# Two graph attention layers followed by a soft mixture of experts

A Trainium2 kernel in raw Bass, and a series of changes to it. Each change is traced through the code, then its result is given.

The kernel runs in phases, each an `nc.Block` in which every engine has its own program and semaphores carry every dependency between engines. `attend` is a software pipeline over `heads * NT` row tiles: sync loads `s_row` per head into two slots, gpsimd and scalar form the two parts of the scores, vector reduces the maximum, scalar takes the exponential, and the tensor engine transposes and multiplies. `rolled` issues the first and last steps as Python integers and the middle ones in a `Fori` of two steps per trip, with two-slot buffers indexed by `u` and `w`. `combine` walks 8 groups of `STEPS` = 4 steps: vector subtracts the maximum, scalar exponentiates into `p`, gpsimd accumulates `sums`, the tensor engine forms products and row sums, and scalar stores each `sum_row`. Each wait names a count that the producing instructions or DMAs must have reached.

## The inputs

The reference program's inputs, by name, type and shape:

~~~text
x: float32 [1250, 768]
src: int32 [41250]
dst: int32 [41250]
L0_gnn_W1: float32 [1024, 768]
L0_gnn_att_src1: float32 [8, 128]
L0_gnn_att_dst1: float32 [8, 128]
L0_gnn_b1: float32 [1024]
L0_gnn_W2: float32 [768, 1024]
L0_gnn_att_src2: float32 [1, 768]
L0_gnn_att_dst2: float32 [1, 768]
L0_gnn_b2: float32 [768]
L0_ffn_phi: float32 [4, 1024, 768]
L0_ffn_w1: float32 [4, 768, 384]
L0_ffn_b1: float32 [4, 384]
L0_ffn_w2: float32 [4, 384, 768]
L0_ffn_b2: float32 [4, 768]
~~~

## The kernel

This version passes the check below. Parts that the changes do not touch are left out, as marked.

~~~python
import numpy as np
import concourse.bass as bass
from concourse import mybir
F32 = mybir.dt.float32
F16 = mybir.dt.float16
I32 = mybir.dt.int32
ALU = mybir.AluOpType
ACT = mybir.ActivationFunctionType
AX_X = mybir.AxisListType.X
ds = bass.ds
P = 128
N = 1250
NT = -(-N // P)
NP = NT * P
E = 41250
ET = -(-E // P)
D = 768
KD = D // P
HEADS = 8
C1 = HEADS * P
KC = C1 // P
EXPERTS = 4
SLOTS = 1024
HID = 384
KH = HID // P
ST = EXPERTS * SLOTS // P
STE = SLOTS // P
HALF = N // 2
BANK = 512
CHUNKS = ((0, 512), (512, 512), (1024, N - 1024))
CHUNKS_PADDED = ((0, 512), (512, 512), (1024, NP - 1024))
NO_NODE = 4095
MASK = 1e30
S_NORM = 256.0
S_WEIGHT = 1024.0
S_ACT = 32.0
S_PROB = 4096.0
S_COMB = 1.0
def at_least(eng, sem, value):
    if not isinstance(value, int) or value > 0:
        eng.wait_ge(sem, value)
def split_product(eng, out, lhs, rhs, first, last):
# ... lines 43 to 45 left out
    return eng.matmul(out, ll, rh, start=False, stop=last, skip_group_check=True)
def rolled(eng, step, first, loop_from, loop_to, end):
    assert (loop_to - loop_from) % 2 == 0
    for k in range(first, loop_from):
        step(k, k % 2)
    with eng.Fori(0, (loop_to - loop_from) // 2) as pair:
        for n in range(2):
            step(2 * pair + (loop_from + n), (loop_from + n) % 2)
    for k in range(loop_to, end):
        step(k, k % 2)
# ... lines 56 to 66 left out
def build(nc, x, edges, w1n, w1t, att1, gb1, w2t, att2, gb2, phi, fw1, fb1, fw2, fb2, out):
    mem = Memory(nc)
    taken = []
    def sem(name):
        taken.append(nc.alloc_semaphore(name=name))
        return taken[-1]
# ... lines 73 to 78 left out
    scratch = {
        "a1": nc.dram_tensor("a1_rows", [HEADS * NT, P], F32).ap(),
        "a2": nc.dram_tensor("a2_rows", [NT, P], F32).ap(),
        "row_max": nc.dram_tensor("row_max_rows", [NT, P], F32).ap(),
        "logits": nc.dram_tensor("logits_t", [ST, P, N], F32).ap(),
        "x1": nc.dram_tensor("x1", [NP, D], F32).ap(),
# ... lines 85 to 154 left out
        def _(eng):
            eng.memset(ident[:, :], 0.0).then_inc(filled, 1)
            eng.memset(picks[:, :, :], 0.0).then_inc(filled, 1)
            eng.memset(one[:, :], 1.0).then_inc(made, 1)
            eng.memset(eps[:, :], 1e-5).then_inc(made, 1)
            eng.memset(zeros[:, :], 0.0).then_inc(made, 1)
            eng.iota(iota[:, :], [[1, NP]], base=0, channel_multiplier=0,
                     allow_small_or_imprecise_dtypes=True).then_inc(made, 1)
            eng.wait_ge(filled, 2)
            eng.affine_select(out=ident[:, :], in_=ident[:, :], compare_op=ALU.not_equal, fill=1.0,
                              base=0, pattern=[[-1, P]], channel_multiplier=1).then_inc(made, 1)
            eng.affine_select(out=picks[:, :, :], in_=picks[:, :, :], compare_op=ALU.not_equal,
                              fill=1.0, base=0, pattern=[[1, EXPERTS], [-1, EXPERTS]],
                              channel_multiplier=0).then_inc(made, 1)
            eng.wait_ge(made, 6)
    return {"ident": ident, "picks": picks, "one": one, "eps": eps, "iota": iota, "zeros": zeros}
def norm_and_turn(nc, mem, sem, const, name, rows, turned):
# ... lines 172 to 183 left out
    with nc.psum_tensor(f"{name}_ps", [P, 2, 2 * BANK], F32) as ps, nc.Block() as block:
        @block.sync
        def _(eng):
            for t in range(NT):
                eng.dma_start(xs[:, t, :], rows[t * P:(t + 1) * P, :]).then_inc(loaded[t], 16)
        @block.vector
        def _(eng):
# ... lines 191 to 203 left out
            def low(t, u):
                eng.wait_ge(hi_ready, t + 1)
                eng.tensor_tensor(lo[:, :, ds(t * P, P)],
                                  ps[:, u, 0:D].rearrange("p (k n) -> p k n", k=KD),
                                  hi[:, :, ds(t * P, P)], ALU.subtract).then_inc(lo_ready, 1)
            def norm(t, u):
                eng.tensor_scalar(normed[:, u, :], xs[:, t, :], mv[:, t, 0:1], rstd[:, t:t + 1],
# ... lines 211 to 219 left out
        def _(eng):
            eng.wait_ge(mean_ready, NT)
            eng.activation(dev[:, :], mv[:, :, 1], ACT.Sqrt, bias=const["eps"][:, 0:1])\
               .then_inc(dev_ready, 1)
            for t in range(NT):
                eng.wait_ge(turned_ready, t + 1)
                eng.activation(hi[:, :, ds(t * P, P)],
                               ps[:, t % 2, 0:D].rearrange("p (k n) -> p k n", k=KD),
                               ACT.Copy).then_inc(hi_ready, 1)
        @block.tensor
        def _(eng):
            for t in range(NT):
                eng.wait_ge(normed_ready, t + 1)
                if t >= 2:
                    eng.wait_ge(lo_ready, t - 1)
                for k in range(KD):
                    last = eng.transpose(ps[:, t % 2, k * P:(k + 1) * P],
                                         normed[:, t % 2, k * P:(k + 1) * P], const["ident"][:, :])
                last.then_inc(turned_ready, 1)
def node_products(nc, mem, sem, const, xt, w1n, w1t, att1, h, nad, a_rows):
# ... lines 240 to 253 left out
    with (
        nc.psum_tensor("np_h", [P, 2, 2 * BANK], F32) as hp,
        nc.psum_tensor("np_v", [P, BANK], F32) as vp,
        nc.psum_tensor("np_a", [P, BANK], F32) as ap,
        nc.psum_tensor("np_t", [P, BANK], F32) as tp,
        nc.Block() as block,
    ):
# ... lines 261 to 263 left out
        def _(eng):
            eng.dma_start(wn[:, :, :], w1n.rearrange("(h c) k -> c h k", c=P)).then_inc(in_wn, 16)
            eng.dma_start(att[:, :, :], att1).then_inc(in_att, 16)
            eng.dma_start(wf[:, :, :], w1t.rearrange("(k p) c -> p k c", p=P)).then_inc(in_wt, 16)
            eng.wait_ge(at_read, 1)
            eng.dma_start(a_rows, a_turned[:, :]).then_inc(stored, 16)
            eng.wait_ge(stored, 16)
        @block.tensor
        def _(eng):
# ... lines 273 to 279 left out
            eng.wait_ge(wt_lo, KD)
            def tile(t, u):
                at_least(eng, h_lo, t - 1)
                for k in range(KD):
                    for c in range(2):
                        cols = slice(c * BANK, (c + 1) * BANK)
                        last = split_product(eng, hp[:, u, cols],
                                             [q[:, k, ds(t * P, P)] for q in xt],
                                             [q[:, k, cols] for q in wt], k == 0, k == KD - 1)
                last.then_inc(h_done, 1)
# ... lines 290 to 295 left out
            with eng.Fori(0, NT) as t:
# ... lines 297 to 300 left out
                last.then_inc(a_done, 1)
            eng.wait_ge(a_read, 1)
            eng.transpose(tp[0:HEADS * NT, 0:P], a_src[:, :, :].rearrange("p h t -> p (h t)"),
                          const["ident"][:, :]).then_inc(at_done, 1)
        @block.scalar
        def _(eng):
            eng.wait_ge(v_done, 1)
            eng.activation(v[0][:, :, :], vv, ACT.Copy, scale=S_WEIGHT).then_inc(v_hi, 1)
            eng.wait_ge(in_wt, 16)
            for k in range(KD):
                eng.activation(wt[0][:, k, :], wf[:, k, :], ACT.Copy, scale=S_WEIGHT).then_inc(wt_hi, 1)
            with eng.Fori(0, NT // 2) as pair:
                for u in range(2):
                    t = 2 * pair + u
                    eng.wait_ge(h_done, t + 1)
                    eng.activation(h[0][:, ds(t, 1), :], hp[:, u, :], ACT.Copy, scale=to_act)\
                       .then_inc(h_hi, 1)
            eng.wait_ge(at_done, 1)
            eng.activation(a_turned[:, :], tp[0:HEADS * NT, 0:P], ACT.Copy).then_inc(at_read, 1)
        @block.vector
        def _(eng):
# ... lines 322 to 337 left out
            eng.tensor_scalar(a_src[:, :, :], av[:, :, 0:HEADS].rearrange("p t h -> p h t"),
                              un, None, ALU.mult).then_inc(a_read, 1)
            eng.tensor_scalar(nad[:, :].rearrange("p (h t) -> p h t", h=HEADS),
                              av[:, :, HEADS:].rearrange("p t h -> p h t"),
                              -0.8 * un, None, ALU.mult).then_inc(a_read, 1)
            eng.wait_ge(a_read, 2)
def count_edges(nc, mem, sem, const, edges, ln_c):
    RING = 4
# ... lines 346 to 370 left out
    with (
        nc.psum_tensor("ce_c", [P, 2, 3 * BANK], F32) as cp,
        nc.psum_tensor("ce_t", [P, BANK], F32) as tp,
        nc.Block() as block,
    ):
        @block.sync
        def _(eng):
            eng.dma_start(raw[:, :, :], edges).then_inc(loaded, 16)
# ... lines 379 to 389 left out
        def _(eng):
            eng.iota(up[:, :], [[1, ET]], base=1, channel_multiplier=0,
                     allow_small_or_imprecise_dtypes=True).then_inc(iotas, 1)
            eng.iota(down[:, :], [[-1, ET]], base=ET, channel_multiplier=0,
                     allow_small_or_imprecise_dtypes=True).then_inc(iotas, 1)
            eng.iota(tiles[:, :], [[1, NT]], base=0, channel_multiplier=0,
                     allow_small_or_imprecise_dtypes=True).then_inc(iotas, 1)
            eng.wait_ge(iotas, 3)
        @block.vector
        def _(eng):
# ... lines 400 to 441 left out
            def finish(j):
# ... lines 443 to 453 left out
                eng.scalar_tensor_tensor(ln_c[:, j, :], penalty[:, :], MASK, lns[:, :],
                                         ALU.mult, ALU.add).then_inc(out_ready, 1)
            for j, first, last, shift in spans(eng):
                with eng.Fori(first, last) as k:
# ... lines 458 to 469 left out
        def _(eng):
            for j in range(NT):
                eng.wait_ge(atleast1, j + 1)
                if j >= 1:
                    eng.wait_ge(out_ready, j)
                eng.activation(lns[:, :], counted[:, j % 2, :], ACT.Ln).then_inc(ln_ready, 1)
# ... lines 476 to 503 left out
def attend(nc, mem, sem, const, name, heads, width, ln_c, h, nad, a_rows, bias, turned=None,
           residual=None, stored=None):
    steps = heads * NT
    s_row = mem("s_row", [P, 2, NP], F32)
    relus = mem("relus", [P, 2, NP], F32)
    q = mem("q", [P, 2, NP], F32)
    pt = [mem(f"pt_{x}", [P, 2, NT, P], F16) for x in ("hi", "lo")]
    top = mem("top", [P, 2], F32)
    neg_top = mem("neg_top", [P, 2], F32)
    gate = mem("gate", [P, 2], F32)
    some_edge = mem("some_edge", [P, 4], F32)
    den = mem("den", [P, 4], F32)
    inv = mem("inv", [P, 2], F32)
    factor = mem("factor", [P, 2], F32)
    rows = mem("rows", [P, 2, width], F32)
    bias_all = mem("bias_all", [P, heads * width], F32)
    in_bias, bias_ready = sem(f"{name}_in_bias"), sem(f"{name}_bias")
    in_s = sem(f"{name}_in_s")
    relu_ready, base_ready, q_ready = sem(f"{name}_relu"), sem(f"{name}_base"), sem(f"{name}_q")
    edge_ready, neg_ready, p_ready = sem(f"{name}_edge"), sem(f"{name}_neg"), sem(f"{name}_p")
    pt_turned, hi_ready, lo_ready = sem(f"{name}_ptt"), sem(f"{name}_hi"), sem(f"{name}_lo")
    out_done, inv_ready, factor_ready = sem(f"{name}_out"), sem(f"{name}_inv"), sem(f"{name}_factor")
    rows_ready, rows_turned = sem(f"{name}_rows"), sem(f"{name}_rows_t")
    th_ready, tl_ready = sem(f"{name}_th"), sem(f"{name}_tl")
    in_x, sum_ready, saved = [sem(f"{name}_in_x{i}") for i in range(2)], sem(f"{name}_sum"), [
        sem(f"{name}_saved{i}") for i in range(2)]
    xs = mem("res", [P, 2, width], F32) if residual is not None else None
    out_scale = S_ACT if turned else 1.0
    with (
        nc.psum_tensor(f"{name}_pt", [P, 2, 3 * BANK], F32) as tp,
        nc.psum_tensor(f"{name}_o", [P, 2, BANK], F32) as op,
        nc.Block() as block,
    ):
        def run(eng, step):
            rolled(eng, step, -1, 5, steps - 1, steps + 3)
        def valid(k):
            return not isinstance(k, int) or 0 <= k < steps
        def head_tile(k):
            return k // NT, k % NT
        @block.sync
        def _(eng):
            eng.dma_start(bias_all[:, :], bias.to_broadcast([P, heads * width])).then_inc(in_bias, 16)
            def load_s(head, slot):
                at_least(eng, in_s, 16 * head)
                at_least(eng, relu_ready, (head - 1) * NT)
                at_least(eng, base_ready, (head - 1) * NT)
                eng.dma_start(s_row[:, slot, :].rearrange("p (t n) -> p t n", t=NT),
                              a_rows[ds(head * NT, NT), :].unsqueeze(0).to_broadcast([P, NT, P]))\
                   .then_inc(in_s, 16)
            for head in range(min(heads, 2)):
                load_s(head, head)
            if heads > 2:
                with eng.Fori(1, heads // 2) as pair:
                    for slot in range(2):
                        load_s(2 * pair + slot, slot)
            if residual is not None:
                def load_x(k):
                    eng.dma_start(xs[:, k % 2, :], residual[k * P:(k + 1) * P, :])\
                       .then_inc(in_x[k % 2], 16)
                load_x(0)
                load_x(1)
                for k in range(steps):
                    eng.wait_ge(rows_ready, k + 1)
                    eng.dma_start(stored[k * P:(k + 1) * P, :], rows[:, k % 2, :])\
                       .then_inc(saved[k % 2], 16)
                    if k + 2 < steps:
                        load_x(k + 2)
                for u in range(2):
                    eng.wait_ge(saved[u], 16 * (steps // 2))
        @block.gpsimd
        def _(eng):
            def step(k, u):
                if valid(k + 1):
                    w = (u + 1) % 2
                    head, j = head_tile(k + 1)
                    eng.wait_ge(in_s, 16 * (head + 1))
                    at_least(eng, pt_turned, k)
                    eng.tensor_tensor(q[:, w, :], s_row[:, ds(head % 2, 1), :],
                                      ln_c[:, ds(j, 1), :], ALU.add).then_inc(base_ready, 1)
            run(eng, step)
        @block.scalar
        def _(eng):
            eng.wait_ge(in_bias, 16)
            eng.activation(bias_all[:, :], bias_all[:, :], ACT.Copy, scale=out_scale)\
               .then_inc(bias_ready, 1)
            def step(k, u):
                w = (u + 1) % 2
                if valid(k + 1):
                    head, j = head_tile(k + 1)
                    eng.wait_ge(in_s, 16 * (head + 1))
                    at_least(eng, q_ready, k)
                    eng.activation(relus[:, w, :], s_row[:, ds(head % 2, 1), :], ACT.Relu,
                                   bias=nad[:, ds(k + 1, 1)], scale=-0.8).then_inc(relu_ready, 1)
                if valid(k):
                    eng.wait_ge(neg_ready, k + 1)
                    at_least(eng, factor_ready, k - 1)
                    eng.activation(q[:, u, :], q[:, u, :], ACT.Exp, bias=neg_top[:, u:u + 1],
                                   accum_out=den[:, u:u + 1]).then_inc(p_ready, 1)
                if turned and valid(k - 3):
                    head, j = head_tile(k - 3)
                    eng.wait_ge(rows_turned, k - 2)
                    eng.activation(turned[0][:, ds(head, 1), ds(j * P, P)],
                                   op[:, w, P:2 * P], ACT.Relu).then_inc(th_ready, 1)
                if valid(k - 1):
                    eng.wait_ge(pt_turned, k)
                    at_least(eng, out_done, k - 2)
                    eng.activation(pt[0][:, w, :, :].rearrange("p t n -> p (t n)"),
                                   tp[:, w, 0:NP], ACT.Copy, scale=S_PROB).then_inc(hi_ready, 1)
            run(eng, step)
        @block.vector
        def _(eng):
            eng.wait_ge(bias_ready, 1)
            def step(k, u):
                w = (u + 1) % 2
                if valid(k + 1):
                    eng.wait_ge(relu_ready, k + 2)
                    eng.wait_ge(base_ready, k + 2)
                    at_least(eng, edge_ready, k)
                    eng.memset(gate[:, w:w + 1], 0.0)
                    eng.tensor_tensor_reduce(q[:, w, :], relus[:, w, :], q[:, w, :], 1.0, -3e38,
                                             ALU.add, ALU.max, top[:, w:w + 1]).then_inc(q_ready, 1)
                    eng.wait_ge(q_ready, k + 2)
                    at_least(eng, p_ready, k)
                    eng.tensor_scalar(neg_top[:, w:w + 1], top[:, w:w + 1], -1.0, None, ALU.mult)\
                       .then_inc(neg_ready, 1)
                    at_least(eng, factor_ready, k)
                    eng.tensor_scalar(some_edge[:, w:w + 1], top[:, w:w + 1], -MASK / 2,
                                      1.0 / (S_PROB * S_ACT) * out_scale, ALU.is_gt, ALU.mult)\
                       .then_inc(edge_ready, 1)
                if turned and valid(k - 3):
                    head, j = head_tile(k - 3)
                    eng.wait_ge(th_ready, k - 2)
                    eng.scalar_tensor_tensor(turned[1][:, ds(head, 1), ds(j * P, P)],
                                             op[:, w, P:2 * P], 0.0,
                                             turned[0][:, ds(head, 1), ds(j * P, P)],
                                             ALU.max, ALU.subtract).then_inc(tl_ready, 1)
                if valid(k - 1):
                    eng.wait_ge(hi_ready, k)
                    eng.scalar_tensor_tensor(pt[1][:, w, :, :].rearrange("p t n -> p (t n)"),
                                             tp[:, w, 0:NP], S_PROB,
                                             pt[0][:, w, :, :].rearrange("p t n -> p (t n)"),
                                             ALU.mult, ALU.subtract).then_inc(lo_ready, 1)
                if valid(k - 2):
                    rows_out(k - 2, u)
                if valid(k):
                    eng.wait_ge(p_ready, k + 1)
                    eng.wait_ge(edge_ready, k + 1)
                    eng.reciprocal(inv[:, u:u + 1], den[:, u:u + 1]).then_inc(inv_ready, 1)
# ... lines 652 to 655 left out
            def rows_out(k, u):
# ... lines 657 to 664 left out
                else:
# ... lines 666 to 671 left out
                    eng.tensor_tensor(rows[:, u, :], xs[:, u, :], bias_all[:, :], ALU.add)\
                       .then_inc(sum_ready, 1)
                    eng.wait_ge(sum_ready, k + 1)
                    half = D // 2
                    eng.scalar_tensor_tensor(rows[:, u, :].rearrange("p (c n) -> p c n", c=2),
                                             op[:, :, 0:half], factor[:, u:u + 1],
                                             rows[:, u, :].rearrange("p (c n) -> p c n", c=2),
                                             ALU.mult, ALU.add).then_inc(rows_ready, 1)
            run(eng, step)
        @block.tensor
        def _(eng):
            def step(k, u):
                w = (u + 1) % 2
                if valid(k):
                    eng.wait_ge(p_ready, k + 1)
                    at_least(eng, lo_ready, k - 1)
                    for t in range(NT):
# ... lines 689 to 691 left out
                if valid(k - 1):
                    head, _ = head_tile(k - 1)
                    eng.wait_ge(lo_ready, k)
                    at_least(eng, tl_ready if turned else rows_ready, k - 2 if turned else k - 1)
                    for t in range(NT):
# ... lines 697 to 709 left out
def second_products(nc, mem, sem, const, h1t, w2t, att2, z, nad, a_rows):
    G = D // 2
# ... lines 712 to 722 left out
    with (
        nc.psum_tensor("sp_z", [P, 2, 2 * BANK], F32) as zp,
        nc.psum_tensor("sp_t", [P, BANK], F32) as tp,
        nc.Block() as block,
    ):
        def banks(u):
            return zp[:, u, :].rearrange("p (c n) -> p c n", c=2)[:, :, 0:G]
# ... lines 730 to 732 left out
        def _(eng):
            eng.dma_start(wf[:, :, :], w2t.rearrange("(k p) c -> p k c", p=P)).then_inc(in_wt, 16)
            eng.dma_start(att[:, :, :], att2.unsqueeze(0).to_broadcast([P, 2, D])).then_inc(in_att, 16)
            eng.wait_ge(at_read, 1)
            eng.dma_start(a_rows, a_turned[:, :]).then_inc(stored, 16)
            eng.wait_ge(stored, 16)
        @block.tensor
        def _(eng):
            eng.wait_ge(wt_lo, KC)
            def tile(t, u):
                at_least(eng, a_read, 2 * t - 2)
                for k in range(KC):
                    for c in range(2):
                        last = split_product(eng, zp[:, u, c * BANK:c * BANK + G],
                                             [q[:, k, ds(t * P, P)] for q in h1t],
                                             [q[:, k, c * G:(c + 1) * G] for q in wt],
                                             k == 0, k == KC - 1)
                last.then_inc(z_done, 1)
            rolled(eng, tile, 0, 2, NT, NT)
            eng.wait_ge(a_read, 2 * NT)
            eng.transpose(tp[0:NT, 0:P], a[:, 0, :], const["ident"][:, :]).then_inc(at_done, 1)
        @block.scalar
        def _(eng):
            eng.wait_ge(in_wt, 16)
            for k in range(KC):
                eng.activation(wt[0][:, k, :], wf[:, k, :], ACT.Copy, scale=S_WEIGHT).then_inc(wt_hi, 1)
            with eng.Fori(0, NT // 2) as pair:
                for u in range(2):
                    t = 2 * pair + u
                    eng.wait_ge(z_done, t + 1)
                    eng.activation(pairs(z[0], t), banks(u), ACT.Copy, scale=1.0 / S_WEIGHT)\
                       .then_inc(z_hi, 1)
            eng.wait_ge(at_done, 1)
            eng.activation(a_turned[:, :], tp[0:NT, 0:P], ACT.Copy).then_inc(at_read, 1)
        @block.vector
        def _(eng):
# ... lines 769 to 774 left out
            def tile(t, u):
                eng.wait_ge(z_hi, t + 1)
                eng.scalar_tensor_tensor(pairs(z[1], t), banks(u), 1.0 / S_WEIGHT, pairs(z[0], t),
                                         ALU.mult, ALU.subtract).then_inc(z_lo, 1)
                for n in range(2):
                    at_least(eng, a_read, 2 * t + n)
                    eng.tensor_tensor_reduce(junk[:, :, :], banks(u),
                                             att[:, n, :].rearrange("p (c m) -> p c m", c=2),
                                             un, 0.0, ALU.mult, ALU.add,
                                             a[:, n, t:t + 1]).then_inc(a_read, 1)
            for t in range(NT):
                tile(t, t % 2)
            eng.wait_ge(a_read, 2 * NT)
            eng.tensor_scalar(nad[:, :], a[:, 1, :], -0.8, None, ALU.mult).then_inc(nad_ready, 1)
            eng.wait_ge(nad_ready, 1)
            eng.wait_ge(z_lo, NT)
def expert_inputs(nc, mem, sem, x2t, fw1, xw):
    W = EXPERTS * HID
    wf = mem("wf", [P, KD, W], F32)
    wt = [mem(f"wt_{q}", [P, KD, W], F16) for q in ("hi", "lo")]
    in_w = [sem(f"ei_in{k}") for k in range(KD)]
    wt_hi, wt_lo, done, hi_ready, lo_ready = (
        sem("ei_wt_hi"), sem("ei_wt_lo"), sem("ei_done"), sem("ei_hi"), sem("ei_lo"))
    scale = S_ACT / (S_NORM * S_WEIGHT)
    with nc.psum_tensor("ei_ps", [P, 2, W], F32) as ps, nc.Block() as block:
        @block.sync
        def _(eng):
            for k in range(KD):
                eng.dma_start(wf[:, k, :], fw1[:, k, :]).then_inc(in_w[k], 16)
        @block.tensor
        def _(eng):
            def tile(t, u):
                at_least(eng, lo_ready, t - 1)
                for k in range(KD):
                    if isinstance(t, int) and t == 0:
                        eng.wait_ge(wt_lo, k + 1)
                    for c in range(W // BANK):
                        cols = slice(c * BANK, (c + 1) * BANK)
                        last = split_product(eng, ps[:, u, cols],
                                             [q[:, k, ds(t * P, P)] for q in x2t],
                                             [q[:, k, cols] for q in wt], k == 0, k == KD - 1)
                last.then_inc(done, 1)
            rolled(eng, tile, 0, 2, NT, NT)
        @block.scalar
        def _(eng):
            for k in range(KD):
                eng.wait_ge(in_w[k], 16)
                eng.activation(wt[0][:, k, :], wf[:, k, :], ACT.Copy, scale=S_WEIGHT).then_inc(wt_hi, 1)
            with eng.Fori(0, NT // 2) as pair:
                for u in range(2):
                    t = 2 * pair + u
                    eng.wait_ge(done, t + 1)
                    eng.activation(xw[0][:, ds(t, 1), :], ps[:, u, :], ACT.Copy, scale=scale)\
                       .then_inc(hi_ready, 1)
        @block.vector
        def _(eng):
            for k in range(KD):
                eng.wait_ge(wt_hi, k + 1)
                eng.scalar_tensor_tensor(wt[1][:, k, :], wf[:, k, :], S_WEIGHT, wt[0][:, k, :],
                                         ALU.mult, ALU.subtract).then_inc(wt_lo, 1)
            with eng.Fori(0, NT // 2) as pair:
                for u in range(2):
                    t = 2 * pair + u
                    eng.wait_ge(hi_ready, t + 1)
                    eng.scalar_tensor_tensor(xw[1][:, ds(t, 1), :], ps[:, u, :], scale,
                                             xw[0][:, ds(t, 1), :], ALU.mult, ALU.subtract)\
                       .then_inc(lo_ready, 1)
def dispatch(nc, mem, sem, const, x2t, xw, phi, fb1, running_max, hid, logits):
    phf = mem("phf", [P, 2, KD, P], F32)
# ... lines 844 to 863 left out
    with (
        nc.psum_tensor("di_l", [P, 3 * BANK], F32) as lp,
        nc.psum_tensor("di_t", [P, 3 * BANK], F32) as tp,
        nc.psum_tensor("di_h", [P, 2, BANK], F32) as hp,
        nc.Block() as block,
    ):
        def valid(s):
            return not isinstance(s, int) or 0 <= s < ST
# ... lines 872 to 874 left out
        def _(eng):
            eng.dma_start(bias[:, :], fb1.to_broadcast([P, EXPERTS * HID])).then_inc(in_bias, 16)
            def step(s, u):
                w = (u + 1) % 2
                if valid(s + 1):
                    at_least(eng, ph_lo, s)
                    eng.dma_start(phf[:, w, :, :], phi[ds(s + 1, 1), :, :, :]).then_inc(in_phi[w], 16)
                if valid(s):
                    eng.wait_ge(lg_ready, s + 1)
                    eng.dma_start(logits[ds(s, 1), :, :], lg[:, u, :]).then_inc(kept[u], 16)
            run(eng, step)
            for u in range(2):
                eng.wait_ge(kept[u], 16 * (ST // 2))
        @block.gpsimd
        def _(eng):
            for u in range(2):
                eng.memset(p[:, u, N:NP], 0.0).then_inc(zeroed, 1)
            eng.memset(running_max[:, :], -3e38).then_inc(max_set, 1)
            eng.wait_ge(max_set, 1)
            eng.wait_ge(zeroed, 2)
        @block.scalar
        def _(eng):
            def step(s, u):
# ... lines 898 to 925 left out
                if valid(s):
# ... lines 927 to 929 left out
                    eng.activation(p[:, u, 0:N], lg[:, u, :], ACT.Exp, bias=neg[:, u:u + 1],
                                   accum_out=den[:, u:u + 1]).then_inc(p_ready, 1)
            run(eng, step)
        @block.vector
        def _(eng):
            eng.wait_ge(in_bias, 16)
            eng.wait_ge(max_set, 1)
            def step(s, u):
# ... lines 938 to 984 left out
                if valid(s):
                    eng.wait_ge(p_ready, s + 1)
                    at_least(eng, gel, 4 * (s - 1))
                    eng.reciprocal(inv[:, u:u + 1], den[:, u:u + 1]).then_inc(inv_ready, 1)
# ... lines 989 to 995 left out
        def _(eng):
            eng.wait_ge(zeroed, 2)
            def step(s, u):
                w = (u + 1) % 2
                if valid(s - 1):
                    eng.wait_ge(p_ready, s)
                    at_least(eng, pt_lo, s - 1)
                    for t in range(NT):
# ... lines 1004 to 1025 left out
def combine(nc, mem, sem, const, running_max, hid, comb, slot_sums, lt, max_rows, logits):
    STEPS = STE // 2
    GROUPS = 2 * EXPERTS
    COLS = ((0, 320), (320, HALF - 320))
    top = mem("top", [P, NP], F32)
    top_col = mem("top_col", [P, NT], F32)
    top_row = mem("top_row", [NT, P], F32)
    p = mem("p", [P, 2, 2, HALF], F32)
    ps = [mem(f"ps_{q}", [P, 2, 2, HALF], F16) for q in ("hi", "lo")]
    sums = mem("sums", [P, 2, 2, HALF], F32)
    sum_row = mem("sum_row", [1, 2, HALF], F32)
    sums_dram = nc.dram_tensor("slot_sums", [EXPERTS, N], F32).ap()
    max_turned, max_col, max_turned2, max_row, row_kept, in_top = (
        sem("co_mt"), sem("co_mc"), sem("co_mt2"), sem("co_mr"), sem("co_kept"), sem("co_top"))
    in_l = [sem(f"co_in{i}") for i in range(STEPS)]
    sub_ready, p_ready, hi_ready, lo_ready, sum_ready = (
        sem("co_sub"), sem("co_p"), sem("co_hi"), sem("co_lo"), sem("co_sum"))
    used, rows_done, row_read = sem("co_used"), sem("co_rows"), sem("co_row_read")
    c_hi, c_lo, pads, sums_in = sem("co_chi"), sem("co_clo"), sem("co_pads"), sem("co_sums_in")
    sums_kept = [sem(f"co_sums_kept{i}") for i in range(2)]
    unscale = S_COMB / (S_PROB * S_ACT)
    BLOCKS = [(ht, c) for ht in range(KH) for c in range(2)]
    def groups(eng, steps, finish):
        def one(G, v, more):
            for i in range(1, STEPS):
                steps(G, v, i)
            if more:
                steps(G + 1, 1 - v, 0)
            finish(G, v)
        steps(0, 0, 0)
        one(0, 0, True)
        one(1, 1, True)
        with eng.Fori(1, GROUPS // 2 - 1) as pair:
            one(2 * pair, 0, True)
            one(2 * pair + 1, 1, True)
        one(GROUPS - 2, 0, True)
        one(GROUPS - 1, 1, False)
    with (
        nc.psum_tensor("co_c", [P, len(BLOCKS), BANK], F32) as cp,
        nc.psum_tensor("co_s", [P, 2, BANK], F32) as sp,
        nc.Block() as block,
    ):
        def turned_max(t):
            return cp[:, t // 4, (t % 4) * P:(t % 4 + 1) * P]
        @block.sync
        def _(eng):
            def load(G, v, i):
                at_least(eng, sub_ready, STEPS * (G - 1) + i + 1)
                half, expert = G // EXPERTS, G % EXPERTS
                eng.dma_start(lt[:, i, :, :],
                              logits[ds(expert * STE + 2 * i, 2), :, ds(half * HALF, HALF)]
                              .rearrange("s p n -> p s n")).then_inc(in_l[i], 16)
            eng.wait_ge(max_row, 1)
            eng.dma_start(max_rows, top_row[:, :]).then_inc(row_kept, 16)
            eng.wait_ge(row_kept, 16)
            eng.dma_start(top[:, :].rearrange("p (t n) -> p t n", t=NT),
                          max_rows.unsqueeze(0).to_broadcast([P, NT, P])).then_inc(in_top, 16)
            groups(eng, load, lambda G, v: None)
            for q in sums_kept:
                eng.wait_ge(q, 16 * (GROUPS // 2))
            eng.wait_ge(pads, 3)
            eng.dma_start(slot_sums[:, 0:N], sums_dram).then_inc(sums_in, 16)
            eng.wait_ge(sums_in, 16)
        @block.gpsimd
        def _(eng):
            for q in comb:
                eng.memset(q[:, :, N:NP], 0.0).then_inc(pads, 1)
            eng.memset(slot_sums[:, :], 1.0).then_inc(pads, 1)
            eng.wait_ge(pads, 3)
            def step(G, v, i):
                k = STEPS * G + i
                if i == 0:
                    return
                if i == 1:
                    at_least(eng, rows_done, G - 1)
                eng.wait_ge(p_ready, k + 1)
                at_least(eng, sum_ready, (STEPS - 1) * G + i - 1)
                eng.tensor_tensor(sums[:, v, :, :], p[:, 0, :, :] if i == 1 else sums[:, v, :, :],
                                  p[:, i % 2, :, :], ALU.add).then_inc(sum_ready, 1)
            groups(eng, step, lambda G, v: None)
        @block.scalar
        def _(eng):
            eng.wait_ge(max_turned2, 1)
            eng.activation(top_row[:, :], sp[0:NT, 0, 0:P], ACT.Copy).then_inc(max_row, 1)
            def step(G, v, i):
                k = STEPS * G + i
                u = i % 2
                eng.wait_ge(sub_ready, k + 1)
                eng.activation(p[:, u, :, :], p[:, u, :, :], ACT.Exp).then_inc(p_ready, 1)
                eng.wait_ge(p_ready, k + 1)
                at_least(eng, used, k - 1)
                eng.activation(ps[0][:, u, :, :], p[:, u, :, :], ACT.Copy, scale=S_PROB)\
                   .then_inc(hi_ready, 1)
            def finish(G, v):
                half, expert = G // EXPERTS, G % EXPERTS
                eng.wait_ge(used, STEPS * (G + 1))
                for n, (ht, c) in enumerate(BLOCKS):
                    a, w = COLS[c]
                    eng.activation(comb[0][:, ds(expert * KH + ht, 1), ds(half * HALF + a, w)],
                                   cp[:, n, 0:w], ACT.Copy, scale=unscale).then_inc(c_hi, 1)
                eng.wait_ge(rows_done, G + 1)
                at_least(eng, sums_kept[v], 8 * (G - v))
                for c, (a, w) in enumerate(COLS):
                    eng.activation(sum_row[:, v, a:a + w], sp[0:1, c, 0:w], ACT.Copy, scale=S_COMB)\
                       .then_inc(row_read, 1)
                eng.wait_ge(row_read, 2 * G + 2)
                eng.dma_start(sums_dram[ds(expert, 1), ds(half * HALF, HALF)], sum_row[:, v, :])\
                   .then_inc(sums_kept[v], 16)
            groups(eng, step, finish)
        @block.vector
        def _(eng):
            eng.wait_ge(max_turned, 1)
            for t in range(NT):
                eng.tensor_reduce(top_col[:, t:t + 1], turned_max(t), AX_X, ALU.max).then_inc(max_col, 1)
            eng.wait_ge(in_top, 16)
            def step(G, v, i):
                k = STEPS * G + i
                half = G // EXPERTS
                u = i % 2
                eng.wait_ge(in_l[i], 16 * (G + 1))
                at_least(eng, sum_ready, (STEPS - 1) * G + (i - 1 if i < 2 else 1 if i == 2 else i - 2))
                at_least(eng, lo_ready, k - 1)
                eng.tensor_tensor(p[:, u, :, :], lt[:, i, :, :],
                                  top[:, ds(half * HALF, HALF)].unsqueeze(1)
                                  .to_broadcast([P, 2, HALF]), ALU.subtract).then_inc(sub_ready, 1)
                eng.wait_ge(hi_ready, k + 1)
                eng.scalar_tensor_tensor(ps[1][:, u, :, :], p[:, u, :, :], S_PROB, ps[0][:, u, :, :],
                                         ALU.mult, ALU.subtract).then_inc(lo_ready, 1)
            def finish(G, v):
                half, expert = G // EXPERTS, G % EXPERTS
                for n, (ht, c) in enumerate(BLOCKS):
                    a, w = COLS[c]
                    eng.wait_ge(c_hi, len(BLOCKS) * G + n + 1)
                    place = (slice(None), ds(expert * KH + ht, 1), ds(half * HALF + a, w))
                    eng.scalar_tensor_tensor(comb[1][place], cp[:, n, 0:w], unscale, comb[0][place],
                                             ALU.mult, ALU.subtract).then_inc(c_lo, 1)
            groups(eng, step, finish)
        @block.tensor
        def _(eng):
# ... lines 1165 to 1171 left out
            def group(G, v):
                expert = G % EXPERTS
                for i in range(STEPS):
                    k = STEPS * G + i
                    eng.wait_ge(lo_ready, k + 1)
                    for n, (ht, c) in enumerate(BLOCKS):
                        a, w = COLS[c]
                        if i == 0:
                            at_least(eng, c_lo, len(BLOCKS) * (G - 1) + n + 1)
                        for s in range(2):
                            mm = split_product(
                                eng, cp[:, n, 0:w],
                                [q[:, ds(expert * STE + 2 * i + s, 1), ht * P:(ht + 1) * P] for q in hid],
                                [q[:, i % 2, s, a:a + w] for q in ps],
                                i == 0 and s == 0, i == STEPS - 1 and s == 1)
                    mm.then_inc(used, 1)
                eng.wait_ge(sum_ready, (STEPS - 1) * (G + 1))
                at_least(eng, row_read, 2 * G)
                for c, (a, w) in enumerate(COLS):
                    for s in range(2):
                        mm = eng.matmul(sp[0:1, c, 0:w], const["one"][:, :], sums[:, v, s, a:a + w],
                                        start=s == 0, stop=s == 1)
                mm.then_inc(rows_done, 1)
            group(0, 0)
            group(1, 1)
            with eng.Fori(1, GROUPS // 2) as pair:
                group(2 * pair, 0)
                group(2 * pair + 1, 1)
def expert_outputs(nc, mem, sem, comb, slot_sums, wf, wt, fw2, fb2, x1, out):
    K = EXPERTS * KH
    G = D // 2
# ... lines 1203 to 1214 left out
    with (
        nc.psum_tensor("eo_y", [P, 2, 2 * BANK], F32) as yp,
        nc.psum_tensor("eo_r", [P, 2, BANK], F32) as rp,
        nc.Block() as block,
    ):
        def banks(u):
            return yp[:, u, :].rearrange("p (c n) -> p c n", c=2)[:, :, 0:G]
        def pairs(x, u):
            return x[:, u, :].rearrange("p (c n) -> p c n", c=2)
# ... lines 1224 to 1228 left out
        def _(eng):
            eng.dma_start(bf[:, :], fb2).then_inc(in_b, 16)
            for k in range(K):
                eng.dma_start(wf[:, k, :], fw2[:, k, :]).then_inc(in_w[k], 16)
            for t in range(NT):
                u = t % 2
                if t >= 2:
                    eng.wait_ge(y_ready, t - 1)
                eng.dma_start(xs[:, u, :], x1[t * P:(t + 1) * P, :]).then_inc(in_x[u], 16)
                if t >= 1:
                    store(eng, t - 1)
            store(eng, NT - 1)
            for u in range(2):
                eng.wait_ge(kept[u], 16 * (NT // 2))
        @block.gpsimd
        def _(eng):
            eng.memset(ones[:, :], 1.0).then_inc(ones_ready, 1)
        @block.scalar
        def _(eng):
            eng.activation(st[0][:, :], slot_sums[:, :], ACT.Copy).then_inc(small_hi, 1)
            eng.wait_ge(in_b, 16)
            eng.activation(bt[0][:, :], bf[:, :], ACT.Copy, scale=S_WEIGHT).then_inc(small_hi, 1)
            for k in range(K):
                eng.wait_ge(in_w[k], 16)
                eng.activation(wt[0][:, k, :], wf[:, k, :], ACT.Copy, scale=S_WEIGHT).then_inc(wt_hi, 1)
        @block.vector
        def _(eng):
# ... lines 1256 to 1264 left out
            for t in range(NT):
# ... lines 1266 to 1275 left out
                eng.scalar_tensor_tensor(pairs(y, u), banks(u), inv[:, u:u + 1], pairs(xs, u),
                                         ALU.mult, ALU.add).then_inc(y_ready, 1)
        @block.tensor
        def _(eng):
            eng.wait_ge(ones_ready, 1)
            eng.wait_ge(small_lo, 2)
            def tile(t, u):
                at_least(eng, y_ready, t - 1)
                for k in range(K):
# ... lines 1285 to 1299 left out
def kernel(**inputs):
# ... lines 1301 to 1322 left out
    args = [nc.dram_tensor(k, v.shape, mybir.dt.from_np(v.dtype), kind="ExternalInput").ap()
            for k, v in arrays.items()]
    out = nc.dram_tensor("out_x", (N, D), F32, kind="ExternalOutput").ap()
# ... lines 1326 to 1329 left out
~~~

## The check

Each version is built for the chip and then run in the instruction-level simulator with its race detector on. The run must end, and the outputs must be finite and agree with the reference within bounds. A version can fail by a data race (a PSUM bank conflict among them), a semaphore race, a deadlock, NaN or inf, wrong values, a read of memory that it has not written, or a refusal by the build. The simulator fills memory that was never written with NaN and refuses most reads of bytes that still belong to an earlier tile.

## Change 1, to the kernel above

~~~diff
--- before.py
+++ after.py
@@ -518,7 +518,7 @@
     rows = mem("rows", [P, 2, width], F32)
     bias_all = mem("bias_all", [P, heads * width], F32)
     in_bias, bias_ready = sem(f"{name}_in_bias"), sem(f"{name}_bias")
-    in_s = sem(f"{name}_in_s")
+    in_s = [sem(f"{name}_in_s{i}") for i in range(2)]
     relu_ready, base_ready, q_ready = sem(f"{name}_relu"), sem(f"{name}_base"), sem(f"{name}_q")
     edge_ready, neg_ready, p_ready = sem(f"{name}_edge"), sem(f"{name}_neg"), sem(f"{name}_p")
     pt_turned, hi_ready, lo_ready = sem(f"{name}_ptt"), sem(f"{name}_hi"), sem(f"{name}_lo")
@@ -535,7 +535,7 @@
         nc.Block() as block,
     ):
         def run(eng, step):
-            rolled(eng, step, -1, 5, steps - 1, steps + 3)
+            rolled(eng, step, -1, 3, steps - 1, steps + 3)
         def valid(k):
             return not isinstance(k, int) or 0 <= k < steps
         def head_tile(k):
@@ -544,12 +544,11 @@
         def _(eng):
             eng.dma_start(bias_all[:, :], bias.to_broadcast([P, heads * width])).then_inc(in_bias, 16)
             def load_s(head, slot):
-                at_least(eng, in_s, 16 * head)
                 at_least(eng, relu_ready, (head - 1) * NT)
                 at_least(eng, base_ready, (head - 1) * NT)
                 eng.dma_start(s_row[:, slot, :].rearrange("p (t n) -> p t n", t=NT),
                               a_rows[ds(head * NT, NT), :].unsqueeze(0).to_broadcast([P, NT, P]))\
-                   .then_inc(in_s, 16)
+                   .then_inc(in_s[slot], 16)
             for head in range(min(heads, 2)):
                 load_s(head, head)
             if heads > 2:
@@ -576,7 +575,8 @@
                 if valid(k + 1):
                     w = (u + 1) % 2
                     head, j = head_tile(k + 1)
-                    eng.wait_ge(in_s, 16 * (head + 1))
+                    for slot in range(2):
+                        at_least(eng, in_s[slot], 16 * ((head + 2 - slot) // 2))
                     at_least(eng, pt_turned, k)
                     eng.tensor_tensor(q[:, w, :], s_row[:, ds(head % 2, 1), :],
                                       ln_c[:, ds(j, 1), :], ALU.add).then_inc(base_ready, 1)
@@ -590,7 +590,8 @@
                 w = (u + 1) % 2
                 if valid(k + 1):
                     head, j = head_tile(k + 1)
-                    eng.wait_ge(in_s, 16 * (head + 1))
+                    for slot in range(2):
+                        at_least(eng, in_s[slot], 16 * ((head + 2 - slot) // 2))
                     at_least(eng, q_ready, k)
                     eng.activation(relus[:, w, :], s_row[:, ds(head % 2, 1), :], ACT.Relu,
                                    bias=nad[:, ds(k + 1, 1)], scale=-0.8).then_inc(relu_ready, 1)
@@ -1143,7 +1144,7 @@
                 half = G // EXPERTS
                 u = i % 2
                 eng.wait_ge(in_l[i], 16 * (G + 1))
-                at_least(eng, sum_ready, (STEPS - 1) * G + (i - 1 if i < 2 else 1 if i == 2 else i - 2))
+                at_least(eng, sum_ready, k - 1)
                 at_least(eng, lo_ready, k - 1)
                 eng.tensor_tensor(p[:, u, :, :], lt[:, i, :, :],
                                   top[:, ds(half * HALF, HALF)].unsqueeze(1)
@@ -1185,7 +1186,7 @@
                                 [q[:, i % 2, s, a:a + w] for q in ps],
                                 i == 0 and s == 0, i == STEPS - 1 and s == 1)
                     mm.then_inc(used, 1)
-                eng.wait_ge(sum_ready, (STEPS - 1) * (G + 1))
+                eng.wait_ge(sum_ready, STEPS * G + STEPS)
                 at_least(eng, row_read, 2 * G)
                 for c, (a, w) in enumerate(COLS):
                     for s in range(2):
~~~

The change gives each `s_row` slot in `attend` its own `in_s` semaphore, starts the rolled loop at step 3, and alters the `sum_ready` thresholds that the vector and tensor engines await in `combine`. Two things are to be checked: whether the `in_s[slot]` counts awaited cover the load of the head being read, and whether gpsimd's `sum_ready` increments in `combine` reach each awaited count in time.

Slot 0 takes the even heads and slot 1 the odd ones, so head h is load h // 2 + 1 of its slot. `16 * ((head + 2 - slot) // 2)` asks for that: 16 and 0 at head 0, 32 and 16 at head 2. The load of head h + 2 waits for `relu_ready` and `base_ready` at 10 * (h + 1), when both readers are done with head h. One load per semaphore is in flight, and the counts cover the head read.

In `combine`, `STEPS` is 4, and gpsimd's `step` returns at `if i == 0:`, so a group adds 3 to `sum_ready`. After group 0 the tensor engine waits at `eng.wait_ge(sum_ready, STEPS * G + STEPS)` for 4 and finds 3.

The fourth increment is gpsimd's add at group 1, i = 1, k = 5, which awaits `p_ready` 6. Scalar has done four steps of group 0 and one of group 1, so `p_ready` is 5. Scalar then enters `finish(0, 0)` and awaits `rows_done` 1, which the tensor engine gives only after its `sum_ready` wait. Tensor awaits gpsimd, gpsimd awaits scalar, scalar awaits tensor: deadlock.

Verdict: it deadlocks.

Result: the version deadlocked.

~~~text
DeadlockException: Deadlock detected!
simulate(): machine quiescent with 23 timeline(s) still parked — deadlock:
  Core 0: ACT waits for PE, PE waits for PL, PL waits for ACT.
  The program has branches, so an instruction said to be still to come may never run.
  Core 0: ACT is stuck at I-7078 (Activation, kernel.py:1130): co_rows (Sem170) is 0 and must be >= 1. PE I-8030 (Matmult, kernel.py:1193) would add 1, but comes 3 instructions after I-8027, where PE is stuck; 3 more instructions would add to it.
  Core 0: PE is stuck at I-8027 (Matmult, kernel.py:1193): co_sum (Sem168) is 3 and must be >= 4. PL I-6955 (TensorTensor, kernel.py:1104) would add 1, but comes 1 instruction after I-6954, where PL is stuck; 14 more instructions would add to it.
[cut]
~~~

## Change 2, to the kernel above

~~~diff
--- before.py
+++ after.py
@@ -510,7 +510,6 @@
     pt = [mem(f"pt_{x}", [P, 2, NT, P], F16) for x in ("hi", "lo")]
     top = mem("top", [P, 2], F32)
     neg_top = mem("neg_top", [P, 2], F32)
-    gate = mem("gate", [P, 2], F32)
     some_edge = mem("some_edge", [P, 4], F32)
     den = mem("den", [P, 4], F32)
     inv = mem("inv", [P, 2], F32)
@@ -518,7 +517,7 @@
     rows = mem("rows", [P, 2, width], F32)
     bias_all = mem("bias_all", [P, heads * width], F32)
     in_bias, bias_ready = sem(f"{name}_in_bias"), sem(f"{name}_bias")
-    in_s = sem(f"{name}_in_s")
+    in_s = [sem(f"{name}_in_s{i}") for i in range(2)]
     relu_ready, base_ready, q_ready = sem(f"{name}_relu"), sem(f"{name}_base"), sem(f"{name}_q")
     edge_ready, neg_ready, p_ready = sem(f"{name}_edge"), sem(f"{name}_neg"), sem(f"{name}_p")
     pt_turned, hi_ready, lo_ready = sem(f"{name}_ptt"), sem(f"{name}_hi"), sem(f"{name}_lo")
@@ -535,7 +534,7 @@
         nc.Block() as block,
     ):
         def run(eng, step):
-            rolled(eng, step, -1, 5, steps - 1, steps + 3)
+            rolled(eng, step, -1, 3, steps - 1, steps + 3)
         def valid(k):
             return not isinstance(k, int) or 0 <= k < steps
         def head_tile(k):
@@ -544,12 +543,11 @@
         def _(eng):
             eng.dma_start(bias_all[:, :], bias.to_broadcast([P, heads * width])).then_inc(in_bias, 16)
             def load_s(head, slot):
-                at_least(eng, in_s, 16 * head)
                 at_least(eng, relu_ready, (head - 1) * NT)
                 at_least(eng, base_ready, (head - 1) * NT)
                 eng.dma_start(s_row[:, slot, :].rearrange("p (t n) -> p t n", t=NT),
                               a_rows[ds(head * NT, NT), :].unsqueeze(0).to_broadcast([P, NT, P]))\
-                   .then_inc(in_s, 16)
+                   .then_inc(in_s[slot], 16)
             for head in range(min(heads, 2)):
                 load_s(head, head)
             if heads > 2:
@@ -576,7 +574,8 @@
                 if valid(k + 1):
                     w = (u + 1) % 2
                     head, j = head_tile(k + 1)
-                    eng.wait_ge(in_s, 16 * (head + 1))
+                    for slot in range(2):
+                        at_least(eng, in_s[slot], 16 * ((head + 2 - slot) // 2))
                     at_least(eng, pt_turned, k)
                     eng.tensor_tensor(q[:, w, :], s_row[:, ds(head % 2, 1), :],
                                       ln_c[:, ds(j, 1), :], ALU.add).then_inc(base_ready, 1)
@@ -590,7 +589,8 @@
                 w = (u + 1) % 2
                 if valid(k + 1):
                     head, j = head_tile(k + 1)
-                    eng.wait_ge(in_s, 16 * (head + 1))
+                    for slot in range(2):
+                        at_least(eng, in_s[slot], 16 * ((head + 2 - slot) // 2))
                     at_least(eng, q_ready, k)
                     eng.activation(relus[:, w, :], s_row[:, ds(head % 2, 1), :], ACT.Relu,
                                    bias=nad[:, ds(k + 1, 1)], scale=-0.8).then_inc(relu_ready, 1)
@@ -619,7 +619,6 @@
                     eng.wait_ge(relu_ready, k + 2)
                     eng.wait_ge(base_ready, k + 2)
                     at_least(eng, edge_ready, k)
-                    eng.memset(gate[:, w:w + 1], 0.0)
                     eng.tensor_tensor_reduce(q[:, w, :], relus[:, w, :], q[:, w, :], 1.0, -3e38,
                                              ALU.add, ALU.max, top[:, w:w + 1]).then_inc(q_ready, 1)
                     eng.wait_ge(q_ready, k + 2)
~~~

The change splits `in_s` in `attend` into one semaphore per `s_row` slot, drops the wait between loads, starts the rolled loop at step 3, and removes `gate` with its memset. Two things are to be checked: whether each pair of `in_s[slot]` waits proves that the head being read has landed, and whether every wait count and slot index in `step` is right from step 3 on.

Loads of heads 0 and 1 are issued with nothing awaited, but they add to different semaphores. Head h is load h // 2 + 1 of slot h % 2, and `16 * ((head + 2 - slot) // 2)` gives 16 and 0 at head 0, 16 and 16 at head 1, 32 and 16 at head 2. The load of head h + 2 waits for `relu_ready` and `base_ready` at 10 * (h + 1). Those counts need all ten tiles of head h read by scalar and by gpsimd, and each read had awaited load h. One load per semaphore is in flight, so the full count means that head has landed. With one head, `in_s[1]` is only asked for 0.

With 80 steps the loop makes 38 trips over k = 3 to 78, and with 10 steps 3 trips over 3 to 8. There `valid` is always true: k - 3 is at least 0 and k + 1 at most `steps - 1`. Counts such as `out_done` at k - 2 start at 1, as for an integer k. `(loop_from + n) % 2` gives 1 at k = 3, the parity of k. The removed memset carried no increment, so no count moves.

Verdict: it passes the check.

Result: the version passed the check.

## Change 3, on top of change 2

~~~diff
--- before.py
+++ after.py
@@ -780,9 +780,8 @@
                     eng.tensor_tensor_reduce(junk[:, :, :], banks(u),
                                              att[:, n, :].rearrange("p (c m) -> p c m", c=2),
                                              un, 0.0, ALU.mult, ALU.add,
-                                             a[:, n, t:t + 1]).then_inc(a_read, 1)
-            for t in range(NT):
-                tile(t, t % 2)
+                                             a[:, n, ds(t, 1)]).then_inc(a_read, 1)
+            rolled(eng, tile, 0, 2, NT, NT)
             eng.wait_ge(a_read, 2 * NT)
             eng.tensor_scalar(nad[:, :], a[:, 1, :], -0.8, None, ALU.mult).then_inc(nad_ready, 1)
             eng.wait_ge(nad_ready, 1)
@@ -1037,11 +1036,11 @@
     max_turned, max_col, max_turned2, max_row, row_kept, in_top = (
         sem("co_mt"), sem("co_mc"), sem("co_mt2"), sem("co_mr"), sem("co_kept"), sem("co_top"))
     in_l = [sem(f"co_in{i}") for i in range(STEPS)]
-    sub_ready, p_ready, hi_ready, lo_ready, sum_ready = (
-        sem("co_sub"), sem("co_p"), sem("co_hi"), sem("co_lo"), sem("co_sum"))
+    sub_ready, p_ready, hi_ready, lo_ready, sum_ready, zero_ready = (
+        sem("co_sub"), sem("co_p"), sem("co_hi"), sem("co_lo"), sem("co_sum"), sem("co_zero"))
     used, rows_done, row_read = sem("co_used"), sem("co_rows"), sem("co_row_read")
-    c_hi, c_lo, pads, sums_in = sem("co_chi"), sem("co_clo"), sem("co_pads"), sem("co_sums_in")
-    sums_kept = [sem(f"co_sums_kept{i}") for i in range(2)]
+    c_hi, c_lo, pads, sums_kept, sums_in = (
+        sem("co_chi"), sem("co_clo"), sem("co_pads"), sem("co_sums_kept"), sem("co_sums_in"))
     unscale = S_COMB / (S_PROB * S_ACT)
     BLOCKS = [(ht, c) for ht in range(KH) for c in range(2)]
     def groups(eng, steps, finish):
@@ -1080,8 +1079,7 @@
             eng.dma_start(top[:, :].rearrange("p (t n) -> p t n", t=NT),
                           max_rows.unsqueeze(0).to_broadcast([P, NT, P])).then_inc(in_top, 16)
             groups(eng, load, lambda G, v: None)
-            for q in sums_kept:
-                eng.wait_ge(q, 16 * (GROUPS // 2))
+            eng.wait_ge(sums_kept, 16 * GROUPS)
             eng.wait_ge(pads, 3)
             eng.dma_start(slot_sums[:, 0:N], sums_dram).then_inc(sums_in, 16)
             eng.wait_ge(sums_in, 16)
@@ -1094,13 +1092,13 @@
             def step(G, v, i):
                 k = STEPS * G + i
                 if i == 0:
-                    return
-                if i == 1:
                     at_least(eng, rows_done, G - 1)
+                    eng.memset(sums[:, v, :, :], 0.0).then_inc(zero_ready, 1)
+                    eng.wait_ge(zero_ready, G + 1)
                 eng.wait_ge(p_ready, k + 1)
-                at_least(eng, sum_ready, (STEPS - 1) * G + i - 1)
-                eng.tensor_tensor(sums[:, v, :, :], p[:, 0, :, :] if i == 1 else sums[:, v, :, :],
-                                  p[:, i % 2, :, :], ALU.add).then_inc(sum_ready, 1)
+                at_least(eng, sum_ready, k)
+                eng.tensor_tensor(sums[:, v, :, :], sums[:, v, :, :], p[:, i % 2, :, :], ALU.add)\
+                   .then_inc(sum_ready, 1)
             groups(eng, step, lambda G, v: None)
         @block.scalar
         def _(eng):
@@ -1123,13 +1121,13 @@
                     eng.activation(comb[0][:, ds(expert * KH + ht, 1), ds(half * HALF + a, w)],
                                    cp[:, n, 0:w], ACT.Copy, scale=unscale).then_inc(c_hi, 1)
                 eng.wait_ge(rows_done, G + 1)
-                at_least(eng, sums_kept[v], 8 * (G - v))
+                at_least(eng, sums_kept, 16 * (G - 1))
                 for c, (a, w) in enumerate(COLS):
                     eng.activation(sum_row[:, v, a:a + w], sp[0:1, c, 0:w], ACT.Copy, scale=S_COMB)\
                        .then_inc(row_read, 1)
                 eng.wait_ge(row_read, 2 * G + 2)
                 eng.dma_start(sums_dram[ds(expert, 1), ds(half * HALF, HALF)], sum_row[:, v, :])\
-                   .then_inc(sums_kept[v], 16)
+                   .then_inc(sums_kept, 16)
             groups(eng, step, finish)
         @block.vector
         def _(eng):
@@ -1142,7 +1140,7 @@
                 half = G // EXPERTS
                 u = i % 2
                 eng.wait_ge(in_l[i], 16 * (G + 1))
-                at_least(eng, sum_ready, (STEPS - 1) * G + (i - 1 if i < 2 else 1 if i == 2 else i - 2))
+                at_least(eng, sum_ready, k - 1)
                 at_least(eng, lo_ready, k - 1)
                 eng.tensor_tensor(p[:, u, :, :], lt[:, i, :, :],
                                   top[:, ds(half * HALF, HALF)].unsqueeze(1)
@@ -1184,7 +1182,7 @@
                                 [q[:, i % 2, s, a:a + w] for q in ps],
                                 i == 0 and s == 0, i == STEPS - 1 and s == 1)
                     mm.then_inc(used, 1)
-                eng.wait_ge(sum_ready, (STEPS - 1) * (G + 1))
+                eng.wait_ge(sum_ready, STEPS * G + STEPS)
                 at_least(eng, row_read, 2 * G)
                 for c, (a, w) in enumerate(COLS):
                     for s in range(2):
~~~

The change rolls the vector loop in `second_products`, and in `combine` makes gpsimd zero `sums` and add every step, with new `sum_ready` counts and one shared `sums_kept`. Two things are to be checked: whether `sum_ready` at `k - 1` shows that the `p` slot being overwritten has been consumed, and whether the shared `sums_kept` count identifies the completed store before `sum_row[:, v, :]` is rewritten.

Vector's `step` writes `p[:, u, :, :]` with `u = i % 2`. `STEPS` is 4, so u is also k % 2, and the previous tenant of the slot is step k - 2. Gpsimd now adds at every i, with one increment of `sum_ready` per k, and each add first waits for `sum_ready` at k. A count of k - 1 thus means that adds 0 to k - 2 are complete, the last being the one that read this slot. Scalar's copy of step k - 2 was awaited through `hi_ready` at k - 1, and vector's own read through `lo_ready` at k - 1. The slot is free.

For `sum_row` the stores of groups 0 and 1 both add 16 to `sums_kept`. `16 * (G - 1)` is -16 and then 0, so neither `finish` waits on `sums_kept` and store 1 is issued while store 0 may be running. At G = 2 scalar waits for 16 and rewrites `sum_row[:, 0, :]`. Issue order on scalar's queue is not completion order for DMAs, so store 1's increments can help make up the 16 while store 0 still reads slot 0. The count names no store, which is a semaphore race on `sums_kept`.

Verdict: it fails with a semaphore race.

Result: the version failed with a semaphore race.

~~~text
SemaphoreRace: Activation (I-7264) waits for semaphore $176 co_sums_kept >= 16, which can be met by Activation (I-7117) (incremented it to 16) and also by Activation (I-7149) (incremented it to 32): on hardware the wait may pass after either.
~~~
